# A change to a kernel

A Trainium2 kernel in raw Bass. Each change is traced through the code before it is run; then its result is given, and at the end why.

## The inputs

From the reference program:

~~~python
kernel_name = 'mk_adaln_d1_jaxref_r4_600426'
_drawn_inputs = setup_inputs
def setup_inputs(seed: int=0):
    np.random.seed(seed)
    _w = jnp.asarray
    def _L0_attn_setup():
        import jax, jax.numpy as jnp
        import numpy as np
        D_MODEL = 256
        N_HEADS = 16
        D_HEAD = 64
        B, S = (8, 256)
        EPS = 1.1920929e-07
        key = jax.random.key(seed)
        k1, k2, k3 = jax.random.split(key, 3)
        x = jax.random.normal(k1, (B, S, D_MODEL), dtype=jnp.float32)
        W_qkv = jax.random.normal(k2, (3 * N_HEADS * D_HEAD, D_MODEL), dtype=jnp.float32) * 0.02
        b_qkv = jnp.zeros((3 * N_HEADS * D_HEAD,), dtype=jnp.float32)
        W_o = jax.random.normal(k3, (D_MODEL, N_HEADS * D_HEAD), dtype=jnp.float32) * 0.02
        b_o = jnp.zeros((D_MODEL,), dtype=jnp.float32)
        return {'x': x, 'W_qkv': W_qkv, 'b_qkv': b_qkv, 'W_o': W_o, 'b_o': b_o}
    _L0_attn_in = _L0_attn_setup()
    def _L0_ffn_setup():
        import jax, jax.numpy as jnp
        import numpy as np
        B, S, D, H, E = (8, 512, 256, 1024, 16)
        key = jax.random.key(seed)
        ks = jax.random.split(key, 4)
        sd = 1.0 / np.sqrt(D).astype(np.float32)
        sh = 1.0 / np.sqrt(H).astype(np.float32)
        return {'x': jax.random.normal(ks[0], (B, S, D), jnp.float32), 'Wg': jax.random.normal(ks[1], (D, E), jnp.float32) * sd, 'bg': jnp.zeros((E,), jnp.float32), 'W1': jax.random.normal(ks[2], (E, D, H), jnp.float32) * sd, 'b1': jnp.zeros((E, H), jnp.float32), 'W2': jax.random.normal(ks[3], (E, H, D), jnp.float32) * sh, 'b2': jnp.zeros((E, D), jnp.float32)}
    _L0_ffn_in = _L0_ffn_setup()
    _L0_c = _w((lambda *s: np.random.randn(*s).astype(np.float32) * 0.05)(4, 256))
    _L0_wmod = _w((lambda *s: np.random.randn(*s).astype(np.float32) * 0.05)(256, 6 * 256) * 256 ** (-0.5))
    _d = {'L0_attn_x': _L0_attn_in['x'], 'L0_attn_W_qkv': _L0_attn_in['W_qkv'], 'L0_attn_b_qkv': _L0_attn_in['b_qkv'], 'L0_attn_W_o': _L0_attn_in['W_o'], 'L0_attn_b_o': _L0_attn_in['b_o'], 'L0_ffn_Wg': _L0_ffn_in['Wg'], 'L0_ffn_bg': _L0_ffn_in['bg'], 'L0_ffn_W1': _L0_ffn_in['W1'], 'L0_ffn_b1': _L0_ffn_in['b1'], 'L0_ffn_W2': _L0_ffn_in['W2'], 'L0_ffn_b2': _L0_ffn_in['b2'], 'L0_c': _L0_c, 'L0_wmod': _L0_wmod}
    _x0 = _d['L0_attn_x']
    _d['L0_attn_x'] = jax.random.normal(jax.random.fold_in(jax.random.key(seed), 1), (4, 1024, 256), dtype=_x0.dtype)
    del _x0
    return _d
def setup_inputs(seed=0):
    import zlib
    import numpy as np
    out = dict(_drawn_inputs(seed))
    spreads = {'L0_attn_b_qkv': (0.0, 0.333),
     'L0_attn_b_o': (0.0, 0.296),
     'L0_ffn_bg': (0.0, 0.501),
     'L0_ffn_b1': (0.0, 0.8),
     'L0_ffn_b2': (0.0, 0.8)}
    factors = {'L0_attn_W_qkv': 4.907}
    for name, (base, spread) in spreads.items():
        noise = np.random.default_rng([zlib.crc32(name.encode()), seed]).standard_normal(out[name].shape)
        drawn = base * np.exp(spread * noise) if base else spread * noise
        out[name] = jnp.asarray(drawn.astype(out[name].dtype))
    for name, factor in factors.items():
        out[name] = (out[name] * factor).astype(out[name].dtype)
    return out
~~~

## The kernel

This version passes the check below. Parts that the changes do not touch are left out, as marked.

~~~python
from contextlib import ExitStack
import concourse.bass as bass
from concourse import mybir
P = 128
B, S, D = 4, 1024, 256
H, DH = 16, 64
PAIRS = H // 2
NG = B * PAIRS
TPB = S // P
NT = B * TPB
NC = D // P
NE, HID = 16, 1024
NM = HID // P
CAP = B * S // NE
HALF = 512
LAG = PAIRS + 1
QKV = 3 * P
WROW = NC * QKV + 2
LN_EPS = 1e-5
RMS_EPS = 1.1920929e-07
BIG = 3.0e38
FAR = float(1 << 20)
ROW = 2 * D + 8
TOKEN, GATE = 2 * D, 2 * D + 1
NW = 4
HS = 8
FILL = 8
ALU = mybir.AluOpType
ACT = mybir.ActivationFunctionType
AX = mybir.AxisListType
# ... lines 31 to 33 left out
ONE = 1
SA, CA, GA, SB, CB, GB = range(6)
RISES = {
# ... lines 37 to 47 left out
    def __init__(self, seg, b, j, pp, before, since):
        self.seg, self.b, self.j, self.pp, self.before, self.since = seg, b, j, pp, before, since
        self.i = 2 * j + pp
        self.g = b * PAIRS - 1 + self.i
        self.tile = self.g - LAG
        self.att_par, self.proj_par = 1 - pp, pp
    def has(self, part):
        return part in self.seg
    def n(self, name):
        per = sum(v for k, v in RISES[name].items() if k in self.seg)
        return self.before[name] + per * self.since
    def of(self, name, k):
        return self.n(name) + k
PROJECTIONS = {0: ("q", 0), 1: ("q", 1), 2: ("k", 0), 3: ("k", 1), 4: ("v", 0), 6: ("v", 1)}
SEGS = [
# ... lines 63 to 68 left out
    (2, 0, 4, (0, 1), ("att", "proj", "ln", "post")),
    (3, 0, 4, (0, 1), ("att", "proj", "post")),
    (4, 0, 1, (0,), ("att", "post")),
    (4, 0, 1, (1,), ("post",)),
    (4, 1, 5, (0, 1), ("post",)),
]
def rises_before(k):
    done = {name: ONE for name in RISES}
    for b, j0, j1, halves, parts in SEGS[:k]:
        steps = (j1 - j0) * len(halves)
        for name, per in RISES.items():
            done[name] += steps * sum(v for part, v in per.items() if part in parts)
    return done
def run_steps(eng, body):
    for k, (b, j0, j1, halves, parts) in enumerate(SEGS):
        before = rises_before(k)
        if j1 - j0 == 1:
            for n, pp in enumerate(halves):
                body(Step(parts, b, j0, pp, before, n))
        else:
            with eng.Fori(j0, j1) as j:
                for pp in halves:
                    body(Step(parts, b, j, pp, before, 2 * (j - j0) + pp))
TOTAL = rises_before(len(SEGS))
def start_counters(eng, sems):
    for x in sems:
        eng.sem_inc(x, ONE)
def settle(eng, passed):
    eng.sem_inc(passed, 1)
def qk_count(st):
    return 8 * 16 * (st.b * PAIRS // 2 + st.j + st.pp)
def zx_count(st):
    return 32 * (st.b * PAIRS // 2 + st.j - (LAG + 1) // 2 + 1)
# ... lines 102 to 109 left out
def adaln_block(nc, x_d, wqkv_d, bv_d, wo_d, bo_d, wg_d, bg_d, w1_d, b1_d, w2_d, b2_d, c_d, wmod_d, out_d):
    keep = ExitStack()
    with keep:
        def dram(name, shape, dt=F32):
            return nc.dram_tensor(name, shape, dt, kind="Internal").ap()
        def sb(name, shape, dt=F32, stack=keep):
            return stack.enter_context(nc.sbuf_tensor(name, shape, dt))
        def sem(name):
            return keep.enter_context(nc.semaphore(name))
        mod_s = dram("mod_s", [B, 6 * D])
        z_s = dram("z_s", [NG, P, S])
        xh_s = dram("xh_s", [NT, P, 2 * D])
        slots_s = dram("slots_s", [NE * CAP, ROW])
        ident = sb("ident", [P, P])
        modB = sb("modB", [P, B, 6, D])
        logits = sb("logits", [P, NT, NE])
        slot_u = sb("slot_u", [P, NT], U32)
        gates = sb("gates", [P, NT])
        mhalf = sb("mhalf", [P, 1])
        woT = sb("woT", [P, PAIRS, D])
        boB = sb("boB", [P, D])
        wg = sb("wg", [P, NC, NE])
        bgB = sb("bgB", [P, NE])
        zt = sb("zt", [P, 2, PAIRS, P])
# ... lines 134 to 143 left out
        att = ExitStack()
        E = sb("E", [P, 2, 2, S], stack=att)
        QS = sb("QS", [P, 2, 2, S], F32R, stack=att)
        KS = sb("KS", [P, 2, 2, 2, S], F32R, stack=att)
        XQ = sb("XQ", [P, 2, S], F32R, stack=att)
        XK = sb("XK", [P, 2, S], F32R, stack=att)
        V = sb("V", [P, 2, TPB, P], stack=att)
# ... lines 151 to 155 left out
        hTh = sb("hTh", [P, 2, NC, S], F32R, stack=att)
        hTl = sb("hTl", [P, 2, NC, S], F32R, stack=att)
        W = sb("W", [P, WROW], stack=att)
# ... lines 159 to 162 left out
        zs = sb("zs", [P, S], stack=att)
        xln = sb("xln", [P, 2, D], stack=att)
# ... lines 165 to 181 left out
        sgn = zs[0:B, 0:2 * D].rearrange("p (a d) -> p a d", a=2)
        blank = KS[:, :, :, :, :].bitcast(F32).rearrange("p a b c t -> p (a b c t)")[:, 0:FILL * ROW]
        att.close()
        moe = ExitStack()
        keep.enter_context(moe)
        hs = sb("hs", [P, HS, ROW])
        W1 = sb("W1", [P, NW, NC, HID])
        W2 = sb("W2", [P, NW, NM, D])
        b1t = sb("b1t", [P, NW, NM])
        b2B = sb("b2B", [P, NW, D])
        xb = sb("xb", [P, NW, 2, ROW])
        tri = sb("tri", [P, P])
        ones = sb("ones", [P, P])
        revj = sb("revj", [P, NE])
        ebase = sb("ebase", [P, NE])
        ra = sb("ra", [P, NT, NE])
        rb = sb("rb", [P, NT, NE])
        rc = sb("rc", [P, NT, NE])
        oh = sb("oh", [P, NT, NE])
        base = sb("base", [P, NT, NE])
        r1 = sb("r1", [P, NT])
        r2 = sb("r2", [P, NT])
        r3 = sb("r3", [P, NT])
        r4 = sb("r4", [P, NT])
        keepm = sb("keepm", [P, NT])
        ext = sb("ext", [P, NT, ROW - 2 * D])
        idx = sb("idx", [P, HS], U32)
        tok = sb("tok", [P, 2, 2], U32)
        bT = sb("bT", [P, 2, NC, CAP])
        hh = sb("hh", [P, 2, NM, CAP])
        grow = sb("grow", [P, 2, D])
        yb = sb("yb", [P, 2, 2, D])
        SC = [keep.enter_context(nc.psum_tensor(f"SC{h}", [P, S], F32)) for h in range(2)]
        Z = keep.enter_context(nc.psum_tensor("Z", [P, S], F32))
        XA = keep.enter_context(nc.psum_tensor("XA", [P, HALF], F32))
        XB = keep.enter_context(nc.psum_tensor("XB", [P, HALF], F32))
# ... lines 218 to 221 left out
        exp_done = [sem(f"exp_done{h}") for h in range(2)]
        auxa_full, auxa_free = s["auxa"], sem("auxa_free")
        auxb_full, auxb_free = s["auxb"], sem("auxb_free")
# ... lines 225 to 228 left out
        z_out = sem("z_out")
        post_out = [sem(f"post_out{k}") for k in range(2)]
# ... lines 231 to 242 left out
        filled = sem("filled")
        moe_const = sem("moe_const")
        route = sem("route")
        route_exp0 = sem("route_exp0")
        route_exp = sem("route_exp")
        onehot = sem("onehot")
        prefix_mm = sem("prefix_mm")
        routed = sem("routed")
        hs_in = [sem(f"hs_in{k}") for k in range(HS)]
        idx_ok = sem("idx_ok")
        ext_ok = sem("ext_ok")
        scattered = [sem(f"scattered{k}") for k in range(HS)]
        we_in = [sem(f"we_in{k}") for k in range(NW)]
# ... lines 256 to 264 left out
        out_done = [sem(f"out_done{k}") for k in range(2)]
        sp_passed, dve_passed, pool_passed = sem("sp_passed"), sem("dve_passed"), sem("pool_passed")
        block = keep.enter_context(nc.Block())
        @block.sync
        def _(sp):
            start_counters(sp, [*post_out])
            sp.dma_start(cT[:, :], c_d).then_inc(mod_in, 16)
# ... lines 272 to 282 left out
            sp.dma_start(modB[:, :, :, :].rearrange("p b k d -> p (b k d)"),
                         mod_s.rearrange("b n -> (b n)").unsqueeze(0).broadcast_to([P, B * 6 * D])).then_inc(modb_in, 16)
            sp.wait_ge(blank_set, 2)
            for k in range(NE * CAP // P // FILL):
                sp.dma_start(slots_s[k * FILL * P:(k + 1) * FILL * P, :].rearrange("(p i) w -> p (i w)", i=FILL), blank).then_inc(filled, 16)
            def step(st):
                g = st.g
                if st.has("post"):
                    t = st.tile
                    bt = t // TPB
                    tt = t % TPB
                    sp.wait_ge(z_out, 16 * (g - 1 if st.has("att") else NG))
                    settle(sp, sp_passed)
                    sp.wait_ge(s["x1"], st.n("x1"))
                    settle(sp, sp_passed)
                    sp.dma_start(zt[:, st.pp, :, :],
                                 z_s[bass.ds(bt * PAIRS, PAIRS), :, bass.ds(tt * P, P)].rearrange("c p t -> p c t")).then_inc(zx_in[st.pp], 16)
                    sp.dma_start(xp[:, st.pp, :], x_d[t]).then_inc(zx_in[st.pp], 16)
                if st.has("proj"):
                    sp.wait_ge(s["wsplit"], st.of("wsplit", 1))
                    settle(sp, sp_passed)
                    sp.dma_start(W[:, :], wqkv_d[(st.i + 1) % PAIRS]).then_inc(w_in, 16)
                if st.has("ln"):
                    sp.wait_ge(s["xn"], st.n("xn"))
# ... lines 307 to 325 left out
                if st.has("post"):
                    sp.wait_ge(s["x1"], st.of("x1", 1))
                    settle(sp, sp_passed)
                    sp.dma_start(xh_s[t][:, D:2 * D], x1[:, st.pp, :]).then_inc(post_out[st.pp], 16)
                    sp.dma_start(out_d[t], x1[:, st.pp, :]).then_inc(post_out[st.pp], 16)
                    sp.wait_ge(s["h2"], st.of("h2", 1))
                    settle(sp, sp_passed)
                    sp.dma_start(xh_s[t][:, 0:D], h2[:, st.pp, :]).then_inc(post_out[st.pp], 16)
            run_steps(sp, step)
            sp.wait_ge(s["pv"], TOTAL["pv"])
            settle(sp, sp_passed)
            sp.wait_ge(s["zevac"], TOTAL["zevac"])
            settle(sp, sp_passed)
            sp.wait_ge(z_out, 16 * NG)
            settle(sp, sp_passed)
            def load_expert(e, pp):
                sp.dma_start(W1[:, pp, :, :], w1_d[e].rearrange("(c p) n -> p c n", p=P)).then_inc(we_in[pp], 16)
                sp.dma_start(W2[:, pp, :, :], w2_d[e].rearrange("(m p) n -> p m n", p=P)).then_inc(we_in[pp], 16)
                sp.dma_start(b1t[:, pp, :], b1_d[e]).then_inc(we_in[pp], 16)
                sp.dma_start(b2B[:, pp, :], b2_d[e].unsqueeze(0).broadcast_to([P, D])).then_inc(we_in[pp], 16)
            def load_slots(e, pp):
                sp.dma_start(xb[:, pp, :, :], slots_s[bass.ds(e * CAP, CAP), :].rearrange("(i p) d -> p i d", p=P)).then_inc(xb_in[pp], 16)
            for k in range(NW):
                load_expert(k, k)
            for k in range(2):
                sp.wait_ge(post_out[k], 48 * NT // 2 + ONE)
                settle(sp, sp_passed)
            for k in range(HS):
                sp.dma_start(hs[:, k, 0:2 * D], xh_s[k]).then_inc(hs_in[k], 16)
            with sp.Fori(1, NT // HS) as j:
                for k in range(HS):
                    sp.wait_ge(scattered[k], 16 * j)
                    settle(sp, sp_passed)
                    sp.dma_start(hs[:, k, 0:2 * D], xh_s[HS * j + k]).then_inc(hs_in[k], 16)
            for k in range(HS):
                sp.wait_ge(scattered[k], 16 * NT // HS)
            for k in range(NW):
                load_slots(k, k)
            with sp.Fori(1, NE // NW) as j:
                for k in range(NW):
                    e = NW * j + k
                    sp.wait_ge(y_mm, e - NW + 1 + ONE)
                    settle(sp, sp_passed)
                    sp.wait_ge(y_done, e - NW + 1 + ONE)
                    settle(sp, sp_passed)
                    sp.wait_ge(tok_ok, e - NW + 1)
                    settle(sp, sp_passed)
                    load_slots(e, k)
                    load_expert(e, k)
        @block.tensor
        def _(pe):
            start_counters(pe, [*scores_done, s["pv"], auxa_full, auxb_full, y_mm])
# ... lines 378 to 472 left out
                if st.has("att"):
                    weigh(TPB - 1)
            run_steps(pe, step)
            pe.wait_ge(onehot, 1)
            pe.wait_ge(moe_const, 6)
            flat = oh[:, :, :].rearrange("p t e -> p (t e)")
            pe.matmul(XA[:, :], tri[:, :], flat, start=True, stop=True)
            pe.matmul(XB[:, :], ones[:, :], flat, start=True, stop=True).then_inc(prefix_mm, 1)
            pe.wait_ge(routed, 1)
            xbT = [XA, XB]
            hid = [SC[0][:, 0:HALF], SC[0][:, HALF:S], SC[1][:, 0:HALF], SC[1][:, HALF:S]]
            yps = [Z[:, 0:HALF], Z[:, HALF:S]]
            def hidden(e, j, k):
                pe.wait_ge(we_in[k], 64 * (j + 1))
                pe.wait_ge(bT_done, e + 1)
                for m in range(4):
# ... lines 489 to 524 left out
        def _(act):
# ... lines 526 to 528 left out
            def step(st):
# ... lines 530 to 562 left out
                if st.has("att"):
                    act.wait_ge(s["pv"], st.of("pv", TPB))
                    act.wait_ge(z_out, 16 * st.g)
                    act.activation(zs[:, :], Z[:, :], ACT.Copy).then_inc(s["zevac"], 1)
                    act.wait_ge(s["zevac"], st.of("zevac", 1))
                    act.dma_start(z_s[st.g], zs[:, :]).then_inc(z_out, 16)
            run_steps(act, step)
            act.wait_ge(route_exp0, 1)
            act.activation(rb[:, :, :], ra[:, :, :], ACT.Exp).then_inc(route_exp, 1)
            hid = [SC[0][:, 0:HALF], SC[0][:, HALF:S], SC[1][:, 0:HALF], SC[1][:, HALF:S]]
            xbT = [XA, XB]
            def rows(e, k):
                act.wait_ge(xbT_mm, e + 1)
                act.activation(bT[:, k % 2, :, :], xbT[k % 2][:, :].rearrange("p (c t) -> p c t", c=NC), ACT.Copy).then_inc(bT_done, 1)
            def hidden(e, k):
                if not isinstance(e, int) or e > 1:
                    act.wait_ge(y_mm, e - 1 + ONE)
                for m in (0, 2):
                    act.wait_ge(hid_mm[m], e + 1)
                    for half in range(2):
                        last = act.activation(hh[:, k % 2, 2 * m + half, :], hid[m][:, half * CAP:(half + 1) * CAP], ACT.Relu,
                                              bias=b1t[:, k, 2 * m + half:2 * m + half + 1])
                    last.then_inc(hid_done[m], 1)
            def expert(j, k):
                e = NW * j + k
                if not isinstance(e, int) or e + 1 < NE:
                    hidden(e + 1, (k + 1) % NW)
                if not isinstance(e, int) or e + 2 < NE:
                    rows(e + 2, (k + 2) % NW)
# ... lines 592 to 596 left out
        def _(dve):
# ... lines 598 to 630 left out
                def link(ins):
                    links[0] += 1
                    ins.then_inc(s["dlink"], 1)
                    dve.wait_ge(s["dlink"], st.of("dlink", links[0]))
# ... lines 635 to 728 left out
            steps = [0]
            def link(ins):
                steps[0] += 1
                ins.then_inc(route, 1)
                dve.wait_ge(route, steps[0])
            def wide(a):
                return a.unsqueeze(2).broadcast_to([P, NT, NE])
            def each(a):
                return a.unsqueeze(1).broadcast_to([P, NT, NE])
            dve.wait_ge(auxb_free, TOTAL["auxb"])
            dve.wait_ge(moe_const, 6)
            link(dve.tensor_reduce(r1[:, :], logits[:, :, :], AX.X, ALU.max))
            dve.tensor_tensor(ra[:, :, :], logits[:, :, :], wide(r1[:, :]), ALU.subtract).then_inc(route_exp0, 1)
            dve.wait_ge(route_exp0, 1)
            link(dve.tensor_scalar(rc[:, :, :], ra[:, :, :], 0.0, None, ALU.is_ge))
            link(dve.tensor_tensor(rc[:, :, :], rc[:, :, :], each(revj[:, :]), ALU.mult))
            link(dve.tensor_reduce(r2[:, :], rc[:, :, :], AX.X, ALU.max))
            dve.tensor_tensor(oh[:, :, :], rc[:, :, :], wide(r2[:, :]), ALU.is_equal).then_inc(onehot, 1)
            dve.wait_ge(route_exp, 1)
            link(dve.tensor_reduce(r3[:, :], rb[:, :, :], AX.X, ALU.add))
            link(dve.reciprocal(r3[:, :], r3[:, :]))
            dve.wait_ge(onehot, 1)
            link(dve.tensor_tensor(rc[:, :, :], oh[:, :, :], each(ebase[:, :]), ALU.mult))
            link(dve.tensor_reduce(r4[:, :], rc[:, :, :], AX.X, ALU.add))
            dve.wait_ge(prefix_mm, 1)
            link(dve.memset(base[:, 0, :], 0.0))
            tot = XB[:, :].rearrange("p (t e) -> p t e", t=NT)
            for t in range(1, NT):
                link(dve.tensor_tensor(base[:, t, :], base[:, t - 1, :], tot[:, t - 1, :], ALU.add))
            link(dve.tensor_tensor(ra[:, :, :], XA[:, :].rearrange("p (t e) -> p t e", t=NT), base[:, :, :], ALU.add))
            link(dve.tensor_tensor(ra[:, :, :], ra[:, :, :], oh[:, :, :], ALU.mult))
            link(dve.tensor_reduce(r1[:, :], ra[:, :, :], AX.X, ALU.add))
            link(dve.tensor_scalar(keepm[:, :], r1[:, :], float(CAP), None, ALU.is_lt))
            link(dve.tensor_tensor(gates[:, :], r3[:, :], keepm[:, :], ALU.mult))
            link(dve.tensor_tensor(r1[:, :], r1[:, :], r4[:, :], ALU.add))
            link(dve.tensor_scalar(r2[:, :], keepm[:, :], -FAR, FAR, ALU.mult, ALU.add))
            link(dve.tensor_tensor(slot_u[:, :], r1[:, :], r2[:, :], ALU.add))
            for b in range(B):
                part = slice(b * TPB, (b + 1) * TPB)
                last = dve.tensor_copy(ext[:, part, 1 + b:2 + b], gates[:, part].unsqueeze(2))
                if b + 1 < B:
                    link(last)
            last.then_inc(routed, 1)
            hid = [SC[0][:, 0:HALF], SC[0][:, HALF:S], SC[1][:, 0:HALF], SC[1][:, HALF:S]]
            def hidden(e, k):
                if not isinstance(e, int) or e > 1:
                    dve.wait_ge(y_mm, e - 1 + ONE)
                for m in (1, 3):
                    dve.wait_ge(hid_mm[m], e + 1)
                    for half in range(2):
                        last = dve.tensor_scalar(hh[:, k % 2, 2 * m + half, :], hid[m][:, half * CAP:(half + 1) * CAP],
                                                 b1t[:, k, 2 * m + half:2 * m + half + 1], 0.0, ALU.add, ALU.max)
                    last.then_inc(hid_done[m], 1)
            FIN = 2 * B + 2
# ... lines 783 to 812 left out
        def _(pool):
# ... lines 814 to 829 left out
            def last_split(par):
                return pool.tensor_tensor(Wl[:, par, :], W[:, 0:NC * QKV], Wh[:, par, :].bitcast(F32), ALU.subtract)
# ... lines 832 to 834 left out
                def link(ins):
                    links[0] += 1
                    ins.then_inc(s["plink"], 1)
                    pool.wait_ge(s["plink"], st.of("plink", links[0]))
# ... lines 839 to 869 left out
            pool.wait_ge(setup_split, 1)
            last_split(0).then_inc(s["wsplit"], 1)
            run_steps(pool, step)
            pool.wait_ge(s["zevac"], TOTAL["zevac"])
            pool.wait_ge(z_out, 16 * NG)
            pool.memset(ext[:, :, :], 0.0).then_inc(moe_const, 1)
            pool.memset(ones[:, :], 1.0).then_inc(moe_const, 1)
            pool.wait_ge(moe_const, 2)
            pool.affine_select(tri[:, :], ones[:, :], pattern=[[1, P]], compare_op=ALU.is_gt, fill=0.0,
                               base=0, channel_multiplier=-1).then_inc(moe_const, 1)
            pool.iota(revj[:, :], pattern=[[-1, NE]], base=NE, channel_multiplier=0,
                      allow_small_or_imprecise_dtypes=True).then_inc(moe_const, 1)
            pool.iota(ebase[:, :], pattern=[[CAP, NE]], base=0, channel_multiplier=0,
                      allow_small_or_imprecise_dtypes=True).then_inc(moe_const, 1)
            pool.iota(ext[:, :, 0:1], pattern=[[P, NT]], base=0, channel_multiplier=1,
                      allow_small_or_imprecise_dtypes=True).then_inc(moe_const, 1)
            pool.wait_ge(routed, 1)
            def scatter(j):
                for k in range(HS):
                    if not isinstance(j, int):
                        pool.wait_ge(scattered[k], 16 * j)
                    settle(pool, pool_passed)
                    pool.tensor_copy(idx[:, k:k + 1], slot_u[:, bass.ds(HS * j + k, 1)]).then_inc(idx_ok, 1)
                    pool.tensor_copy(hs[:, k, 2 * D:ROW].unsqueeze(1), ext[:, bass.ds(HS * j + k, 1), :]).then_inc(ext_ok, 1)
                    pool.wait_ge(idx_ok, HS * j + k + 1)
                    pool.wait_ge(ext_ok, HS * j + k + 1)
                    pool.wait_ge(hs_in[k], 16 * (j + 1))
                    settle(pool, pool_passed)
                    pool.indirect_dma_start(slots_s, bass.IndirectOffsetOnAxis(idx[:, k:k + 1], 0), hs[:, k, :], None,
                                            bounds_check=NE * CAP - 1, oob_is_err=False).then_inc(scattered[k], 16)
            scatter(0)
            with pool.Fori(1, NT // HS) as j:
                scatter(j)
            out_rows = out_d.rearrange("t p d -> (t p) d")
            def expert(j, k):
                e = NW * j + k
                pool.wait_ge(xb_in[k], 16 * (j + 1))
# ... lines 907 to 919 left out
def kernel(**inputs):
# ... lines 921 to 943 left out
    for name, v in arrays.items():
        v = np.ascontiguousarray(v)
        feeds[f"in_{name}"] = v
        args.append(nc.dram_tensor(f"in_{name}", v.shape, mybir.dt.from_np(v.dtype), kind="ExternalInput").ap())
    args.append(nc.dram_tensor("out", [NT, P, D], F32, kind="ExternalOutput").ap())
# ... lines 949 to 952 left out
~~~

## The check

Each version is built for the chip and then run in the instruction-level simulator with its race detector on. The run must end, and the outputs must be finite and agree with the reference within bounds. A version can fail by a data race, a semaphore race, a deadlock, NaN or inf, wrong values, a read of memory that it has not written, or a refusal by the build. The simulator fills memory that was never written with NaN and refuses most reads of bytes that still belong to an earlier tile.

## Change 1, to the kernel above

~~~diff
--- before.py
+++ after.py
@@ -24,6 +24,10 @@
 TOKEN, GATE = 2 * D, 2 * D + 1
 NW = 4
 HS = 8
+TAIL = TPB + 1
+T0 = NT - TAIL
+GROUPS = [(0, 1)] + [(1 + 2 * k, 2) for k in range(TPB // 2)]
+LOTS = [(0, NT - TPB), (NT - TPB, NT)]
 FILL = 8
 ALU = mybir.AluOpType
 ACT = mybir.ActivationFunctionType
@@ -69,8 +73,6 @@
     (2, 0, 4, (0, 1), ("att", "proj", "ln", "post")),
     (3, 0, 4, (0, 1), ("att", "proj", "post")),
     (4, 0, 1, (0,), ("att", "post")),
-    (4, 0, 1, (1,), ("post",)),
-    (4, 1, 5, (0, 1), ("post",)),
 ]
 def rises_before(k):
     done = {name: ONE for name in RISES}
@@ -112,7 +114,13 @@
     with keep:
         def dram(name, shape, dt=F32):
             return nc.dram_tensor(name, shape, dt, kind="Internal").ap()
+        place, top = {}, [0]
         def sb(name, shape, dt=F32, stack=keep):
+            place[name] = top[0]
+            size = 4
+            for n in shape[1:]:
+                size *= n
+            top[0] += -(-size // 32) * 32
             return stack.enter_context(nc.sbuf_tensor(name, shape, dt))
         def sem(name):
             return keep.enter_context(nc.semaphore(name))
@@ -182,35 +190,46 @@
         sgn = zs[0:B, 0:2 * D].rearrange("p (a d) -> p a d", a=2)
         blank = KS[:, :, :, :, :].bitcast(F32).rearrange("p a b c t -> p (a b c t)")[:, 0:FILL * ROW]
         att.close()
-        moe = ExitStack()
-        keep.enter_context(moe)
-        hs = sb("hs", [P, HS, ROW])
+        top[0] = place["E"]
+        xb = sb("xb", [P, NW, 2, ROW])
+        hs = xb[:, :, :, :].rearrange("p a b w -> p (a b) w")
         W1 = sb("W1", [P, NW, NC, HID])
         W2 = sb("W2", [P, NW, NM, D])
         b1t = sb("b1t", [P, NW, NM])
         b2B = sb("b2B", [P, NW, D])
-        xb = sb("xb", [P, NW, 2, ROW])
+        ra = sb("ra", [P, NT, NE])
+        rb = sb("rb", [P, NT, NE])
+        rc = sb("rc", [P, NT, NE])
+        small = [sb(n, [P, NT]) for n in ("r1", "r2", "r3", "r4", "keepm")]
+        r1, r2, r3, r4, keepm = small
+        assert top[0] <= place["hTh"]
+        zA = hTh[:, :, :, :].bitcast(F32).rearrange("p a c t -> p (a c) t")
+        zB = hTl[:, :, :, :].bitcast(F32).rearrange("p a c t -> p (a c) t")
+        sb("left_below_z", [P, (place["hTh"] - top[0]) // 4])
+        hh = sb("hh", [P, 2, NM, CAP])
+        bT = sb("bT", [P, 2, NC, CAP])
+        grow = sb("grow", [P, 2, D])
+        yb = sb("yb", [P, 2, 2, D])
+        assert top[0] <= place["W"]
+        sb("left_below_w", [P, (place["W"] - top[0]) // 4])
+        th = sb("th", [P, TAIL, ROW])
+        assert top[0] <= place["zs"]
+        sb("left_zs", [P, (place["xln"] - top[0]) // 4])
         tri = sb("tri", [P, P])
         ones = sb("ones", [P, P])
         revj = sb("revj", [P, NE])
         ebase = sb("ebase", [P, NE])
-        ra = sb("ra", [P, NT, NE])
-        rb = sb("rb", [P, NT, NE])
-        rc = sb("rc", [P, NT, NE])
         oh = sb("oh", [P, NT, NE])
         base = sb("base", [P, NT, NE])
-        r1 = sb("r1", [P, NT])
-        r2 = sb("r2", [P, NT])
-        r3 = sb("r3", [P, NT])
-        r4 = sb("r4", [P, NT])
-        keepm = sb("keepm", [P, NT])
         ext = sb("ext", [P, NT, ROW - 2 * D])
         idx = sb("idx", [P, HS], U32)
         tok = sb("tok", [P, 2, 2], U32)
-        bT = sb("bT", [P, 2, NC, CAP])
-        hh = sb("hh", [P, 2, NM, CAP])
-        grow = sb("grow", [P, 2, D])
-        yb = sb("yb", [P, 2, 2, D])
+        tst = sb("tst", [P, 2, 6])
+        tmv = sb("tmv", [P, 2, 2])
+        tve = sb("tve", [P, 2])
+        trs = sb("trs", [P, 2])
+        tT = zt[:, 0, 0:2 * NC, :]
+        tp = zt[:, 0, 2 * NC:4 * NC, :].rearrange("p (q c) t -> p q (c t)", q=2)
         SC = [keep.enter_context(nc.psum_tensor(f"SC{h}", [P, S], F32)) for h in range(2)]
         Z = keep.enter_context(nc.psum_tensor("Z", [P, S], F32))
         XA = keep.enter_context(nc.psum_tensor("XA", [P, HALF], F32))
@@ -243,6 +262,18 @@
         filled = sem("filled")
         moe_const = sem("moe_const")
         route = sem("route")
+        tail_z0 = sem("tail_z0")
+        tail_z = sem("tail_z")
+        tail_x = sem("tail_x")
+        tail_wo = sem("tail_wo")
+        tail_ve = sem("tail_ve")
+        tail_rs = sem("tail_rs")
+        tail_h2 = sem("tail_h2")
+        tail_turned = sem("tail_turned")
+        tail_tT = sem("tail_tT")
+        tail_gates = sem("tail_gates")
+        tail_out = sem("tail_out")
+        tail_scattered = sem("tail_scattered")
         route_exp0 = sem("route_exp0")
         route_exp = sem("route_exp")
         onehot = sem("onehot")
@@ -265,6 +296,11 @@
         out_done = [sem(f"out_done{k}") for k in range(2)]
         sp_passed, dve_passed, pool_passed = sem("sp_passed"), sem("dve_passed"), sem("pool_passed")
         block = keep.enter_context(nc.Block())
+        def load_expert(eng, e, k):
+            eng.dma_start(W1[:, k, :, :], w1_d[e].rearrange("(c p) n -> p c n", p=P)).then_inc(we_in[k], 16)
+            eng.dma_start(W2[:, k, :, :], w2_d[e].rearrange("(m p) n -> p m n", p=P)).then_inc(we_in[k], 16)
+            eng.dma_start(b1t[:, k, :], b1_d[e]).then_inc(we_in[k], 16)
+            eng.dma_start(b2B[:, k, :], b2_d[e].unsqueeze(0).broadcast_to([P, D])).then_inc(we_in[k], 16)
         @block.sync
         def _(sp):
             start_counters(sp, [*post_out])
@@ -285,19 +321,35 @@
             sp.wait_ge(blank_set, 2)
             for k in range(NE * CAP // P // FILL):
                 sp.dma_start(slots_s[k * FILL * P:(k + 1) * FILL * P, :].rearrange("(p i) w -> p (i w)", i=FILL), blank).then_inc(filled, 16)
+            def load_tail(st):
+                sp.wait_ge(s["wsplit"], st.of("wsplit", 1))
+                sp.wait_ge(s["hi"], st.n("hi"))
+                sp.wait_ge(auxa_full, st.n("auxa"))
+                sp.wait_ge(auxb_full, st.n("auxb"))
+                sp.wait_ge(auxa_free, st.n("auxa"))
+                sp.wait_ge(auxb_free, st.n("auxb"))
+                b0, t0 = T0 // TPB, T0 % TPB
+                sp.dma_start(zt[:, 1, :, :], z_s[b0 * PAIRS:(b0 + 1) * PAIRS, :, t0 * P:(t0 + 1) * P].rearrange("c p t -> p c t")).then_inc(tail_z0, 16)
+                sp.dma_start(th[:, 0, D:2 * D], x_d[T0]).then_inc(tail_x, 16)
+                sp.dma_start(th[:, 1:TAIL, D:2 * D], x_d[T0 + 1:NT].rearrange("t p d -> p t d")).then_inc(tail_x, 16)
+                sp.dma_start(zA, z_s[NG - PAIRS:NG - 4].rearrange("c p t -> p c t")).then_inc(tail_z, 16)
+                sp.wait_ge(z_out, 16 * (NG - 1))
+                sp.dma_start(zB[:, 0:3, :], z_s[NG - 4:NG - 1].rearrange("c p t -> p c t")).then_inc(tail_z, 16)
             def step(st):
                 g = st.g
                 if st.has("post"):
                     t = st.tile
                     bt = t // TPB
                     tt = t % TPB
-                    sp.wait_ge(z_out, 16 * (g - 1 if st.has("att") else NG))
+                    sp.wait_ge(z_out, 16 * (g - 1))
                     settle(sp, sp_passed)
                     sp.wait_ge(s["x1"], st.n("x1"))
                     settle(sp, sp_passed)
                     sp.dma_start(zt[:, st.pp, :, :],
                                  z_s[bass.ds(bt * PAIRS, PAIRS), :, bass.ds(tt * P, P)].rearrange("c p t -> p c t")).then_inc(zx_in[st.pp], 16)
                     sp.dma_start(xp[:, st.pp, :], x_d[t]).then_inc(zx_in[st.pp], 16)
+                    if isinstance(st.b, int) and st.b == B:
+                        load_tail(st)
                 if st.has("proj"):
                     sp.wait_ge(s["wsplit"], st.of("wsplit", 1))
                     settle(sp, sp_passed)
@@ -333,32 +385,28 @@
                     sp.dma_start(xh_s[t][:, 0:D], h2[:, st.pp, :]).then_inc(post_out[st.pp], 16)
             run_steps(sp, step)
             sp.wait_ge(s["pv"], TOTAL["pv"])
-            settle(sp, sp_passed)
             sp.wait_ge(s["zevac"], TOTAL["zevac"])
-            settle(sp, sp_passed)
-            sp.wait_ge(z_out, 16 * NG)
-            settle(sp, sp_passed)
-            def load_expert(e, pp):
-                sp.dma_start(W1[:, pp, :, :], w1_d[e].rearrange("(c p) n -> p c n", p=P)).then_inc(we_in[pp], 16)
-                sp.dma_start(W2[:, pp, :, :], w2_d[e].rearrange("(m p) n -> p m n", p=P)).then_inc(we_in[pp], 16)
-                sp.dma_start(b1t[:, pp, :], b1_d[e]).then_inc(we_in[pp], 16)
-                sp.dma_start(b2B[:, pp, :], b2_d[e].unsqueeze(0).broadcast_to([P, D])).then_inc(we_in[pp], 16)
             def load_slots(e, pp):
                 sp.dma_start(xb[:, pp, :, :], slots_s[bass.ds(e * CAP, CAP), :].rearrange("(i p) d -> p i d", p=P)).then_inc(xb_in[pp], 16)
-            for k in range(NW):
-                load_expert(k, k)
             for k in range(2):
-                sp.wait_ge(post_out[k], 48 * NT // 2 + ONE)
-                settle(sp, sp_passed)
+                sp.wait_ge(post_out[k], 48 * ((T0 + 1 - k) // 2) + ONE)
             for k in range(HS):
                 sp.dma_start(hs[:, k, 0:2 * D], xh_s[k]).then_inc(hs_in[k], 16)
-            with sp.Fori(1, NT // HS) as j:
+            sp.wait_ge(tail_h2, 1)
+            sp.dma_start(xh_s[T0], th[:, 0, 0:2 * D]).then_inc(tail_out, 16)
+            sp.dma_start(out_d[T0], th[:, 0, D:2 * D]).then_inc(tail_out, 16)
+            sp.wait_ge(tail_out, 32)
+            with sp.Fori(1, LOTS[0][1] // HS) as j:
                 for k in range(HS):
                     sp.wait_ge(scattered[k], 16 * j)
                     settle(sp, sp_passed)
                     sp.dma_start(hs[:, k, 0:2 * D], xh_s[HS * j + k]).then_inc(hs_in[k], 16)
+            sp.wait_ge(tail_h2, len(GROUPS))
+            sp.dma_start(out_d[T0 + 1:NT].rearrange("t p d -> p t d"), th[:, 1:TAIL, D:2 * D]).then_inc(tail_out, 16)
             for k in range(HS):
-                sp.wait_ge(scattered[k], 16 * NT // HS)
+                sp.wait_ge(scattered[k], 16 * LOTS[0][1] // HS)
+            sp.wait_ge(tail_scattered, 16 * TPB)
+            sp.wait_ge(tail_out, 48)
             for k in range(NW):
                 load_slots(k, k)
             with sp.Fori(1, NE // NW) as j:
@@ -371,7 +419,7 @@
                     sp.wait_ge(tok_ok, e - NW + 1)
                     settle(sp, sp_passed)
                     load_slots(e, k)
-                    load_expert(e, k)
+                    load_expert(sp, e, k)
         @block.tensor
         def _(pe):
             start_counters(pe, [*scores_done, s["pv"], auxa_full, auxb_full, y_mm])
@@ -473,12 +521,59 @@
                 if st.has("att"):
                     weigh(TPB - 1)
             run_steps(pe, step)
-            pe.wait_ge(onehot, 1)
-            pe.wait_ge(moe_const, 6)
-            flat = oh[:, :, :].rearrange("p t e -> p (t e)")
-            pe.matmul(XA[:, :], tri[:, :], flat, start=True, stop=True)
-            pe.matmul(XB[:, :], ones[:, :], flat, start=True, stop=True).then_inc(prefix_mm, 1)
+            pe.wait_ge(auxa_free, TOTAL["auxa"])
+            pe.wait_ge(auxb_free, TOTAL["auxb"])
+            for h in range(2):
+                pe.wait_ge(exp_done[h], TOTAL["expd"])
+            pe.wait_ge(s["zevac"], TOTAL["zevac"])
+            def project_out(n):
+                u0, size = GROUPS[n]
+                pe.wait_ge(*((tail_z0, 16) if n == 0 else (tail_z, 32)))
+                for u in range(u0, u0 + size):
+                    bank = XA[:, 0:D] if u == 0 else SC[(u - 1) // 4][:, (u - 1) % 4 * D:((u - 1) % 4 + 1) * D]
+                    for c in range(PAIRS):
+                        if u == 0:
+                            z = zt[:, 1, c, :]
+                        else:
+                            z = [zA[:, c % 4, :], zB[:, c % 4, :]][c // 4] if c < PAIRS - 1 else zs
+                            z = z[:, (u - 1) * P:u * P]
+                        last = pe.matmul(bank, z, woT[:, c, :], start=(c == 0), stop=(c == PAIRS - 1))
+                last.then_inc(tail_wo, 1)
+            def gate_logits(n):
+                u0, size = GROUPS[n]
+                pe.wait_ge(tail_h2, n + 1)
+                for q in range(size):
+                    for c in range(NC):
+                        last = pe.transpose(Z[:, (q * NC + c) * P:(q * NC + c + 1) * P],
+                                            th[:, u0 + q, c * P:(c + 1) * P], ident[:, :])
+                last.then_inc(tail_turned, 1)
+                pe.wait_ge(tail_tT, n + 1)
+                for q in range(size):
+                    for c in range(NC):
+                        at = HALF + (u0 + q) * NE
+                        last = pe.matmul(Z[:, at:at + NE], tT[:, q * NC + c, :], wg[:, c, :], start=(c == 0), stop=(c == NC - 1))
+                last.then_inc(tail_gates, 1)
+            def ranks(lot):
+                t0, t1 = LOTS[lot]
+                pe.wait_ge(onehot, lot + 1)
+                pe.wait_ge(moe_const, 6)
+                flat = oh[:, t0:t1, :].rearrange("p t e -> p (t e)")
+                pe.matmul(XA[:, 0:(t1 - t0) * NE], tri[:, :], flat, start=True, stop=True)
+                pe.matmul(XB[:, 0:(t1 - t0) * NE], ones[:, :], flat, start=True, stop=True).then_inc(prefix_mm, 1)
+            project_out(0)
+            project_out(1)
+            gate_logits(0)
+            project_out(2)
+            gate_logits(1)
+            ranks(0)
+            project_out(3)
+            gate_logits(2)
+            project_out(4)
+            gate_logits(3)
+            gate_logits(4)
             pe.wait_ge(routed, 1)
+            ranks(1)
+            pe.wait_ge(routed, 2)
             xbT = [XA, XB]
             hid = [SC[0][:, 0:HALF], SC[0][:, HALF:S], SC[1][:, 0:HALF], SC[1][:, HALF:S]]
             yps = [Z[:, 0:HALF], Z[:, HALF:S]]
@@ -565,10 +660,25 @@
                     act.wait_ge(z_out, 16 * st.g)
                     act.activation(zs[:, :], Z[:, :], ACT.Copy).then_inc(s["zevac"], 1)
                     act.wait_ge(s["zevac"], st.of("zevac", 1))
-                    act.dma_start(z_s[st.g], zs[:, :]).then_inc(z_out, 16)
+                    if not (isinstance(st.b, int) and st.b == B):
+                        act.dma_start(z_s[st.g], zs[:, :]).then_inc(z_out, 16)
             run_steps(act, step)
-            act.wait_ge(route_exp0, 1)
-            act.activation(rb[:, :, :], ra[:, :, :], ACT.Exp).then_inc(route_exp, 1)
+            act.wait_ge(s["pv"], TOTAL["pv"])
+            for k in range(NW):
+                load_expert(act, k, k)
+            def turned(n):
+                act.wait_ge(tail_turned, n + 1)
+                size = GROUPS[n][1] * NC
+                act.activation(tT[:, 0:size, :], Z[:, 0:size * P].rearrange("p (c t) -> p c t", c=size), ACT.Copy).then_inc(tail_tT, 1)
+            def lot_exp(lot):
+                t0, t1 = LOTS[lot]
+                act.wait_ge(route_exp0, lot + 1)
+                act.activation(rb[:, t0:t1, :], ra[:, t0:t1, :], ACT.Exp).then_inc(route_exp, 1)
+            turned(0)
+            lot_exp(0)
+            for n in range(1, len(GROUPS)):
+                turned(n)
+            lot_exp(1)
             hid = [SC[0][:, 0:HALF], SC[0][:, HALF:S], SC[1][:, 0:HALF], SC[1][:, HALF:S]]
             xbT = [XA, XB]
             def rows(e, k):
@@ -731,44 +841,90 @@
                 steps[0] += 1
                 ins.then_inc(route, 1)
                 dve.wait_ge(route, steps[0])
-            def wide(a):
-                return a.unsqueeze(2).broadcast_to([P, NT, NE])
-            def each(a):
-                return a.unsqueeze(1).broadcast_to([P, NT, NE])
-            dve.wait_ge(auxb_free, TOTAL["auxb"])
+            def norm_tail(n):
+                u0, size = GROUPS[n]
+                tiles = slice(u0, u0 + size)
+                b = (T0 + u0) // TPB
+                def each(row):
+                    return row.unsqueeze(1).broadcast_to([P, size, D])
+                x1_, h2_, rows = th[:, tiles, D:2 * D], th[:, tiles, 0:D], tp[:, 0:size, :]
+                bank = XA[:, 0:D] if u0 == 0 else SC[(u0 - 1) // 4][:, (u0 - 1) % 4 * D:((u0 - 1) % 4 + size) * D]
+                dve.wait_ge(tail_wo, n + 1)
+                link(dve.tensor_tensor(rows, bank.rearrange("p (q d) -> p q d", q=size), each(boB[:, :]), ALU.add))
+                link(dve.tensor_tensor(rows, rows, each(modB[:, b, GA, :]), ALU.mult))
+                dve.wait_ge(tail_x, 32)
+                link(dve.tensor_tensor(x1_, rows, x1_, ALU.add))
+                for q in range(size):
+                    link(dve.bn_stats(tst[:, q, :], th[:, u0 + q, D:2 * D]))
+                for q in range(size):
+                    link(dve.bn_aggr(tmv[:, q, :], tst[:, q, :]))
+                dve.tensor_scalar(tve[:, 0:size], tmv[:, 0:size, 1], LN_EPS, None, ALU.add).then_inc(tail_ve, 1)
+                dve.wait_ge(tail_rs, n + 1)
+                for q in range(size):
+                    link(dve.tensor_scalar(th[:, u0 + q, 0:D], th[:, u0 + q, D:2 * D], tmv[:, q, 0:1], trs[:, q:q + 1],
+                                           ALU.subtract, ALU.mult))
+                link(dve.tensor_tensor(h2_, h2_, each(modB[:, b, CB, :]), ALU.mult))
+                dve.tensor_tensor(h2_, h2_, each(modB[:, b, SB, :]), ALU.add).then_inc(tail_h2, 1)
+            def tail_logits(n):
+                u0, size = GROUPS[n]
+                dve.wait_ge(tail_gates, n + 1)
+                at = HALF + u0 * NE
+                link(dve.tensor_tensor(logits[:, T0 + u0:T0 + u0 + size, :],
+                                       Z[:, at:at + size * NE].rearrange("p (q e) -> p q e", q=size),
+                                       bgB[:, :].unsqueeze(1).broadcast_to([P, size, NE]), ALU.add))
+            def route_lot(lot):
+                t0, t1 = LOTS[lot]
+                tiles, count = slice(t0, t1), t1 - t0
+                def wide(a):
+                    return a[:, tiles].unsqueeze(2).broadcast_to([P, count, NE])
+                def each(a):
+                    return a.unsqueeze(1).broadcast_to([P, count, NE])
+                ra_, rb_, rc_, oh_ = (x[:, tiles, :] for x in (ra, rb, rc, oh))
+                link(dve.tensor_reduce(r1[:, tiles], logits[:, tiles, :], AX.X, ALU.max))
+                dve.tensor_tensor(ra_, logits[:, tiles, :], wide(r1), ALU.subtract).then_inc(route_exp0, 1)
+                dve.wait_ge(route_exp0, lot + 1)
+                link(dve.tensor_scalar(rc_, ra_, 0.0, None, ALU.is_ge))
+                link(dve.tensor_tensor(rc_, rc_, each(revj[:, :]), ALU.mult))
+                link(dve.tensor_reduce(r2[:, tiles], rc_, AX.X, ALU.max))
+                dve.tensor_tensor(oh_, rc_, wide(r2), ALU.is_equal).then_inc(onehot, 1)
+                dve.wait_ge(route_exp, lot + 1)
+                link(dve.tensor_reduce(r3[:, tiles], rb_, AX.X, ALU.add))
+                link(dve.reciprocal(r3[:, tiles], r3[:, tiles]))
+                dve.wait_ge(onehot, lot + 1)
+                link(dve.tensor_tensor(rc_, oh_, each(ebase[:, :]), ALU.mult))
+                link(dve.tensor_reduce(r4[:, tiles], rc_, AX.X, ALU.add))
+                if t0 == 0:
+                    link(dve.memset(base[:, 0, :], 0.0))
+                dve.wait_ge(prefix_mm, lot + 1)
+                tot = XB[:, 0:count * NE].rearrange("p (t e) -> p t e", t=count)
+                for t in range(t0 + 1, min(t1 + 1, NT)):
+                    link(dve.tensor_tensor(base[:, t, :], base[:, t - 1, :], tot[:, t - 1 - t0, :], ALU.add))
+                link(dve.tensor_tensor(ra_, XA[:, 0:count * NE].rearrange("p (t e) -> p t e", t=count), base[:, tiles, :], ALU.add))
+                link(dve.tensor_tensor(ra_, ra_, oh_, ALU.mult))
+                link(dve.tensor_reduce(r1[:, tiles], ra_, AX.X, ALU.add))
+                link(dve.tensor_scalar(keepm[:, tiles], r1[:, tiles], float(CAP), None, ALU.is_lt))
+                link(dve.tensor_tensor(gates[:, tiles], r3[:, tiles], keepm[:, tiles], ALU.mult))
+                link(dve.tensor_tensor(r1[:, tiles], r1[:, tiles], r4[:, tiles], ALU.add))
+                link(dve.tensor_scalar(r2[:, tiles], keepm[:, tiles], -FAR, FAR, ALU.mult, ALU.add))
+                link(dve.tensor_tensor(slot_u[:, tiles], r1[:, tiles], r2[:, tiles], ALU.add))
+                for b in range(t0 // TPB, t1 // TPB):
+                    part = slice(b * TPB, (b + 1) * TPB)
+                    last = dve.tensor_copy(ext[:, part, 1 + b:2 + b], gates[:, part].unsqueeze(2))
+                    if b + 1 < t1 // TPB or lot == 1:
+                        link(last)
+                if lot == 1:
+                    last = dve.tensor_copy(th[:, 1:TAIL, 2 * D:ROW], ext[:, tiles, :])
+                last.then_inc(routed, 1)
+            norm_tail(0)
+            norm_tail(1)
             dve.wait_ge(moe_const, 6)
-            link(dve.tensor_reduce(r1[:, :], logits[:, :, :], AX.X, ALU.max))
-            dve.tensor_tensor(ra[:, :, :], logits[:, :, :], wide(r1[:, :]), ALU.subtract).then_inc(route_exp0, 1)
-            dve.wait_ge(route_exp0, 1)
-            link(dve.tensor_scalar(rc[:, :, :], ra[:, :, :], 0.0, None, ALU.is_ge))
-            link(dve.tensor_tensor(rc[:, :, :], rc[:, :, :], each(revj[:, :]), ALU.mult))
-            link(dve.tensor_reduce(r2[:, :], rc[:, :, :], AX.X, ALU.max))
-            dve.tensor_tensor(oh[:, :, :], rc[:, :, :], wide(r2[:, :]), ALU.is_equal).then_inc(onehot, 1)
-            dve.wait_ge(route_exp, 1)
-            link(dve.tensor_reduce(r3[:, :], rb[:, :, :], AX.X, ALU.add))
-            link(dve.reciprocal(r3[:, :], r3[:, :]))
-            dve.wait_ge(onehot, 1)
-            link(dve.tensor_tensor(rc[:, :, :], oh[:, :, :], each(ebase[:, :]), ALU.mult))
-            link(dve.tensor_reduce(r4[:, :], rc[:, :, :], AX.X, ALU.add))
-            dve.wait_ge(prefix_mm, 1)
-            link(dve.memset(base[:, 0, :], 0.0))
-            tot = XB[:, :].rearrange("p (t e) -> p t e", t=NT)
-            for t in range(1, NT):
-                link(dve.tensor_tensor(base[:, t, :], base[:, t - 1, :], tot[:, t - 1, :], ALU.add))
-            link(dve.tensor_tensor(ra[:, :, :], XA[:, :].rearrange("p (t e) -> p t e", t=NT), base[:, :, :], ALU.add))
-            link(dve.tensor_tensor(ra[:, :, :], ra[:, :, :], oh[:, :, :], ALU.mult))
-            link(dve.tensor_reduce(r1[:, :], ra[:, :, :], AX.X, ALU.add))
-            link(dve.tensor_scalar(keepm[:, :], r1[:, :], float(CAP), None, ALU.is_lt))
-            link(dve.tensor_tensor(gates[:, :], r3[:, :], keepm[:, :], ALU.mult))
-            link(dve.tensor_tensor(r1[:, :], r1[:, :], r4[:, :], ALU.add))
-            link(dve.tensor_scalar(r2[:, :], keepm[:, :], -FAR, FAR, ALU.mult, ALU.add))
-            link(dve.tensor_tensor(slot_u[:, :], r1[:, :], r2[:, :], ALU.add))
-            for b in range(B):
-                part = slice(b * TPB, (b + 1) * TPB)
-                last = dve.tensor_copy(ext[:, part, 1 + b:2 + b], gates[:, part].unsqueeze(2))
-                if b + 1 < B:
-                    link(last)
-            last.then_inc(routed, 1)
+            tail_logits(0)
+            route_lot(0)
+            for n in range(2, len(GROUPS)):
+                norm_tail(n)
+            for n in range(1, len(GROUPS)):
+                tail_logits(n)
+            route_lot(1)
             hid = [SC[0][:, 0:HALF], SC[0][:, HALF:S], SC[1][:, 0:HALF], SC[1][:, HALF:S]]
             def hidden(e, k):
                 if not isinstance(e, int) or e > 1:
@@ -870,8 +1026,6 @@
             pool.wait_ge(setup_split, 1)
             last_split(0).then_inc(s["wsplit"], 1)
             run_steps(pool, step)
-            pool.wait_ge(s["zevac"], TOTAL["zevac"])
-            pool.wait_ge(z_out, 16 * NG)
             pool.memset(ext[:, :, :], 0.0).then_inc(moe_const, 1)
             pool.memset(ones[:, :], 1.0).then_inc(moe_const, 1)
             pool.wait_ge(moe_const, 2)
@@ -883,23 +1037,36 @@
                       allow_small_or_imprecise_dtypes=True).then_inc(moe_const, 1)
             pool.iota(ext[:, :, 0:1], pattern=[[P, NT]], base=0, channel_multiplier=1,
                       allow_small_or_imprecise_dtypes=True).then_inc(moe_const, 1)
+            def tail_pow(n, size=2):
+                pool.wait_ge(tail_ve, n + 1)
+                pool.tensor_tensor(trs[:, 0:size], tve[:, 0:size], mhalf[:, :].broadcast_to([P, size]), ALU.pow).then_inc(tail_rs, 1)
+            tail_pow(0, 1)
+            tail_pow(1)
             pool.wait_ge(routed, 1)
             def scatter(j):
-                for k in range(HS):
-                    if not isinstance(j, int):
-                        pool.wait_ge(scattered[k], 16 * j)
-                    settle(pool, pool_passed)
-                    pool.tensor_copy(idx[:, k:k + 1], slot_u[:, bass.ds(HS * j + k, 1)]).then_inc(idx_ok, 1)
-                    pool.tensor_copy(hs[:, k, 2 * D:ROW].unsqueeze(1), ext[:, bass.ds(HS * j + k, 1), :]).then_inc(ext_ok, 1)
-                    pool.wait_ge(idx_ok, HS * j + k + 1)
-                    pool.wait_ge(ext_ok, HS * j + k + 1)
-                    pool.wait_ge(hs_in[k], 16 * (j + 1))
-                    settle(pool, pool_passed)
-                    pool.indirect_dma_start(slots_s, bass.IndirectOffsetOnAxis(idx[:, k:k + 1], 0), hs[:, k, :], None,
-                                            bounds_check=NE * CAP - 1, oob_is_err=False).then_inc(scattered[k], 16)
+                for ks in (range(HS // 2), range(HS // 2, HS)):
+                    for k in ks:
+                        if not isinstance(j, int):
+                            pool.wait_ge(scattered[k], 16 * j)
+                        settle(pool, pool_passed)
+                        pool.tensor_copy(idx[:, k:k + 1], slot_u[:, bass.ds(HS * j + k, 1)]).then_inc(idx_ok, 1)
+                        pool.tensor_copy(hs[:, k, 2 * D:ROW].unsqueeze(1), ext[:, bass.ds(HS * j + k, 1), :]).then_inc(ext_ok, 1)
+                    for k in ks:
+                        pool.wait_ge(idx_ok, HS * j + k + 1)
+                        pool.wait_ge(ext_ok, HS * j + k + 1)
+                        pool.wait_ge(hs_in[k], 16 * (j + 1))
+                        settle(pool, pool_passed)
+                        pool.indirect_dma_start(slots_s, bass.IndirectOffsetOnAxis(idx[:, k:k + 1], 0), hs[:, k, :], None,
+                                                bounds_check=NE * CAP - 1, oob_is_err=False).then_inc(scattered[k], 16)
+            tail_pow(2)
             scatter(0)
-            with pool.Fori(1, NT // HS) as j:
+            with pool.Fori(1, LOTS[0][1] // HS) as j:
+                tail_pow(j + 2)
                 scatter(j)
+            pool.wait_ge(routed, 2)
+            for k in range(TPB):
+                pool.indirect_dma_start(slots_s, bass.IndirectOffsetOnAxis(slot_u[:, NT - TPB + k:NT - TPB + k + 1], 0), th[:, 1 + k, :], None,
+                                        bounds_check=NE * CAP - 1, oob_is_err=False).then_inc(tail_scattered, 16)
             out_rows = out_d.rearrange("t p d -> (t p) d")
             def expert(j, k):
                 e = NW * j + k
~~~

### Trace

1. Hunks in order.
 - Constants: `TAIL` = 9, `T0` = 23, `GROUPS` = (0,1),(1,2),(3,2),(5,2),(7,2), `LOTS` = (0,24),(24,32). `SEGS` loses nine post steps.
 - `sb` keeps an address ledger. After `att.close()`, `hs` becomes a view of `xb`; `zA`/`zB` view `hTh`/`hTl`; `th` covers `W` onward; `tT`/`tp` are halves of `zt[:, 0]`.
 - Twelve `tail_*` semaphores; `load_expert` becomes shared.
 - SP: `load_tail`, fewer final waits, tile 23 stored early, new scatter totals.
 - PE: `project_out`, `gate_logits`, `ranks`. ACT: last z store dropped, first expert loads, `turned`, `lot_exp`. DVE: `norm_tail`, `tail_logits`, `route_lot`. Pool: two waits dropped, `tail_pow`, split scatter, direct scatter from `th`.

2. Which tiles remain? The last step has b=4, i=0, so `g` = 4*8-1 = 31 and `tile` = 31-9 = 22. Tiles 23 to 31 are left, matching `T0` and `TAIL`. Tile 23 is batch 2, offset 7; group 0 covers it, and groups 1 to 4 cover batch 3. `norm_tail` selects b=2, then b=3.

3. Can SP's z reads arrive early? The post wait is `16 * (g - 1)` = 480, so groups 0 to 29 are stored. `zA` reads groups 24 to 27, and tile 23 reads 16 to 23. Before `zB` reads 28 to 30, SP waits 496. Group 31 never goes to DRAM; PE reads it from `zs` after `zevac` TOTAL. ACT's last `z_out` wait is 496, also reachable. Semaphore counts `tail_z` 32, `tail_z0` 16 and `tail_x` 32 equal their DMA counts.

4. Are those destinations free? `load_tail` waits for the prior counts of both aux banks, full and free, which close earlier projection reads of `hTh`, `hTl`, the weights and `zt[:, 1]`. `wsplit` is waited at `st.of("wsplit", 1)` in a step without "proj". Could that never arrive? SP uses the same offset before loading W in step 0; an extra setup increment, `last_split(0)`, precedes the loop. With the counter starting at `ONE`, the last projection step leaves exactly n+1. The start call lies in left-out lines, so this is consistent but not fully printed.

5. Overlays in bytes. From E: `xb` 16640, W1 32768, W2 32768, b1t 128, b2B 4096, three 2048s and 640 give 93184. E through V is 90112 and more buffers follow before `hTh`; the assertion checks the fit. `hh` is 16384, exactly `hTh`; `bT`, `grow`, `yb` total 10240 within `hTl`. Expert writes there follow PE's `routed` 2, after `project_out(4)`. `th` takes 18720 bytes and the assertion keeps it below `zs`. `left_zs` reserves `zs`. ACT writes expert weights after `pv` TOTAL, so the E, Q, K and V reads are done.

6. Pool lost `zevac` and `z_out` waits before `memset(ext)`. The small buffers now start at `xln`, above `zs`, so those two waits no longer protect their bytes. What else sat above `xln`, and Pool's own last-step waits, are in left-out lines; no printed conflicting access appears.

7. `zt[:, 0]` still serves tile 22. DVE writes `tp` only after `tail_wo` 1, and ACT writes `tT` after `tail_turned` 1. PE issued tile 22's reads before both, and the Trainium skill's tensor page states that matmuls finish in program order. This closes.

8. PSUM for projections: group 0 uses XA, and groups 1 to 4 take one 512-column bank of SC each. Before writing, PE waits both aux free totals, `exp_done` and `zevac`. `ranks(0)` reuses XA after `onehot` 1, past DVE's read. `ranks(1)` waits `routed` 1, past the last XA/XB read of lot 0.

9. Z bank 0: transposes of a pair fill 4*128 = 512 columns. `gate_logits(n+1)` comes after PE waited `tail_tT` n+1, so ACT's copy has ended.

10. Z bank 1 holds all logits: columns 512 to 655. Can PE write it while DVE reads? `gate_logits(1)` needs `tail_tT` 2, and ACT does `lot_exp(0)` first, which waits `route_exp0` from after `tail_logits(0)`; ordered. Later, `tail_h2` 5 releases PE's `gate_logits(4)` while DVE proceeds to `tail_logits(1)` to `(3)`. Those read columns 528 to 623 while PE later writes 624 to 655: disjoint bytes in the same bank, with no wait between. The PSUM page calls simultaneous access a collision.

11. How close are they? PE must run four transposes, then ACT copies 512 columns, then PE reaches bank 1. DVE needs three 32-element adds, whose `tail_gates` 2 to 4 were mostly met by the end of `norm_tail(4)`. The reads probably end first; this is timing, not a wait, so it stays a risk. `start=True` there clears bits, not data, and each logits group completes before the next.

12. Cross-engine cycle? DVE `norm_tail(0)` needs `tail_rs` 1, from Pool after constants. `route_lot(0)` needs `prefix_mm` 1; PE reaches it after `gate_logits(1)`, which needs ACT past `lot_exp(0)`, which DVE has already released. Pool order is pow 0, 1, routed 1, pow 2, scatter 0, then (pow 3, scatter 1), (pow 4, scatter 2). Scatter 0 needs tiles 0 to 7 only; SP loads them before waiting `tail_h2`. SP's reload loop needs `tail_h2` 1, from `norm_tail(0)`. No cycle.

13. Routing data. Lot 0 fills base 0 to 24, since the loop ends at `min(t1 + 1, NT)`; lot 1 fills 25 to 31 from `tot[t - 25]`. Thus ranks run across lots. `ext` for lot 1 is linked before the copy into `th`, whose [P, 8, 8] shapes agree. `logits` 0 to 22 precede DVE's `tail_wo` wait through PE's `auxb_free` wait.

14. Post counts: k=0 has 12 tiles (0 to 22), k=1 has 11, matching `(T0 + 1 - k) // 2`. Tile 23 is stored and waited at `tail_out` 32 before its reload. `scattered` is 16*24/8 = 48 for three trips; `tail_scattered` is 128 for eight DMAs, awaited in full. `tail_out` 48 precedes the slot loads into `xb`, and therefore output scatter.

15. `tve` and `trs` are single buffers: DVE rewrites `tve` after `tail_rs`, and Pool rewrites `trs` only after the next `tail_ve`, behind linked readers. Operands are legal: Pool touches only SBUF, and DVE takes one PSUM input per add.

16. Forecast: no certain fault is found. The riskiest new access is the shared logits bank of step 10: byte overlap is closed by `at = HALF + (u0 + q) * NE`, while bank overlap rests on timing. The next risk is Pool's earlier memset over unseen attention buffers. A pass is the more likely result.

Verdict before the run: it passes the check (chance of passing: 66 in 100).

### Result

The version failed with a data race.

~~~text
PsumBankConflict: PSUM bank conflict (core 0): DVE READ(Z) and the earlier PE WRITE(Z) both use PSUM bank 5, partitions 0-31, and nothing orders them: the earlier instruction is PE instruction #5056 and engine DVE is only synchronized with PE instructions through #5048.
Prior Instruction I-4108 :  PE Matmult out=[dt.float32@Z_set+608:[[1024, 128], [1, 16]]] in=[dt.float32@wg_set+16:[[32, 128], [1, 16]], dt.float32@zt_set+384:[[2048, 128], [1, 128]]] start_tensor_calc=False stop_tensor_calc=True tile_size=(128, 128) tile_position=(0, 0)  update:S[tail_gates]++1
Current Instruction I-8729 : DVE TensorTensor wait:S[tail_gates]>=2 out=[dt.float32@logits_set+384:[[512, 128], [1, 32]]] in=[dt.float32@Z_set+528:[[1024, 128], [1, 32]], dt.float32@bgB_set:[[16, 128], [0, 2], [1, 16]]] op=AluOpType.add  update:S[route]++1
~~~

## Trying a fix

Step 10 found it: DVE's `tail_logits(1)`, waiting `tail_gates` >= 2, reads `Z` from 528 while PE #5056, group 3's last logits matmul, writes from 608 in bank 5. DVE must wait for `len(GROUPS)` increments first, without holding PE between groups.

~~~diff
--- before.py
+++ after.py
@@ -923,4 +923,5 @@
             for n in range(2, len(GROUPS)):
                 norm_tail(n)
+            dve.wait_ge(tail_gates, len(GROUPS))
             for n in range(1, len(GROUPS)):
                 tail_logits(n)
~~~

The wait for `tail_gates` 5 orders every logits write before the four reads. It adds no cycle: PE's `gate_logits(4)` needs `tail_h2` 5 and ACT's `turned(4)`, both released after `norm_tail(4)`, which DVE has passed. `tail_logits(0)` is already ordered before bank 5's next write by `lot_exp(0)`. The remaining risk is a second fault in lot 1, the direct scatter or the expert overlays, none of which the stopped run has cleared. Chance of passing: 77 in 100.

The patched version passed the check.

The run bears out the added wait: `tail_logits(1)` now follows all five logits groups, and the patched version passed the check, though it was not run on a chip. It cures the fault. It gives up the overlap of DVE's adds for groups 1 to 3 with PE's later logits matmuls. Moving the reads earlier and making PE wait for each would also order the bank.

## Why change 1 failed

The checker, like the Trainium skill's PSUM page, guards by bank and quadrant: two engines' accesses there need an order even on disjoint columns. Before the change these tiles took the ordinary post steps, likely kept apart by the full and free counters of the aux banks. By that page, a chip would be harmed if the two met: a collision error, and colliding readers mostly get wrong data. No run here shows whether they would meet in time.

The trace in hindsight. Step 10 found the shared bank and the missing wait; step 11 then set it aside: "The reads probably end first; this is timing, not a wait, so it stays a risk." The check asks for an ordering, so the unordered pair fails whatever the timing. Step 16 still forecast a pass with "no certain fault is found".

Step 10 named only `gate_logits(4)`, while the run reports the last write of `gate_logits(3)`, so "Step 10 found it" above holds for the bank and the missing wait, not for this pair. `gate_logits(3)` is just as unordered against `tail_logits(1)`, since `tail_h2` 4 comes from `norm_tail(3)`, a whole `norm_tail(4)` before the read. `gate_logits(2)` is ordered, because PE issues it before `project_out(4)`, whose `tail_wo` 5 DVE has waited for. Listing PE's calls against DVE's loop `for n in range(1, len(GROUPS))` would have shown this.

The trace's second doubt, step 6's earlier `pool.memset(ext[:, :, :], 0.0)`, is left unchanged in the patched version, which passed the check.

To carry over. When two engines access the same PSUM bank and quadrant, look for a wait, or a chain of waits, that puts each pair of their accesses in one order or the other, group by group; disjoint columns and likely timing do not order them.
